# A change to a kernel

A Trainium2 kernel in Tile. Each change is traced through the code before it is run; then its result is given, and at the end why.

## The inputs

The reference program's inputs, by name, type and shape:

~~~text
x: float32 [8, 16, 256, 256]
L0_conv_weights: float32 [3, 3, 16, 8, 16]
L1_conv_base_weight: float32 [16, 16, 9, 9]
L1_conv_spline_weight: float32 [16, 16, 9, 9, 8]
L1_conv_spline_scaler: float32 [16, 16, 9, 9]
L1_conv_bias_weight: float32 [16]
L2_conv_Wq: float32 [256, 256]
L2_conv_bq: float32 [256]
L2_conv_Wk: float32 [256, 256]
L2_conv_bk: float32 [256]
L2_conv_Wv: float32 [256, 256]
L2_conv_bv: float32 [256]
L3_conv_weight: float32 [16, 16, 3, 3]
~~~

## The kernel

This version passes the check below. Parts that the changes do not touch are left out, as marked.

~~~python
import heapq
from contextlib import ExitStack
import numpy as np
import concourse.bass as bass
import concourse.tile as tile
from concourse import mybir
from concourse._compat import with_exitstack
F32 = mybir.dt.float32
AF = mybir.ActivationFunctionType
ALU = mybir.AluOpType
AX = mybir.AxisListType
PSUM = bass.MemoryType.PSUM
DRAM = bass.MemoryType.DRAM
B, C, H, W = 8, 16, 256, 256
P = 128
WP = W + 2
# ... lines 17 to 23 stand in the diff
    hi, lo = p // 16, p % 16
    fold = np.stack([h * 16 + lo[:, None] == np.arange(32)[None, :] for h in range(2)], 1)
    unfold = np.zeros((4, 2, C, 2, 4, P), np.float32)
    for h in range(2):
        for k in range(4):
            unfold[k, h, :, h, k] = np.arange(C)[:, None] == lo[None, :]
    sel = np.stack([16 * g + 8 * h + hi[:, None] == np.arange(32)[None, :] for g in range(2) for h in range(2)], 1)
    spread = np.zeros((4, 2, 2, 8, 2, 2, 8, C), np.float32)
# ... lines 32 to 35 left out
    diff = np.zeros((B, C, C, B), np.float32)
    for i in range(C):
        for a in range(B - 1):
            diff[a, i, i, a] = 1.0
            diff[B - 1, i, i, a] = -1.0
        diff[:, i, i, B - 1] = 1.0 / B
    parts = {
        "pair": 0.5 * (p[:, None] // 2 == p[None, :] // 2),
        "diff": diff.reshape(P, P),
        "fold": fold.reshape(P, 2 * 32),
        "unfold": unfold.reshape(P, 8 * P),
        "sel": sel.reshape(P, 4 * 32),
        "spread": spread.reshape(P, 4 * P),
# ... lines 49 to 61 left out
    at = 0
    cols = []
    for name, a in parts.items():
        a = np.asarray(a, np.float32)
        _CONST[name] = (at, a.shape[1])
        at += a.shape[1]
        cols.append(a)
    return np.ascontiguousarray(np.concatenate(cols, 1))
def _padding():
    z = 1.5 - np.arange(P) % 4
    d = np.abs(np.abs(z) - 2)
# ... lines 73 to 83 stand in the diff
    step = np.float32(-(np.log(10000.0) / n))
    div = np.exp(np.arange(0, n, 2, dtype=np.float32) * step).astype(np.float32)
    ang = (pos * div).astype(np.float32)
    emb = np.zeros((C * n, n), np.float32)
    emb[:, 0::2] = np.sin(ang)
    emb[:, 1::2] = np.cos(ang)
    emb = emb.reshape(C, 2, P, 2, 8, 16)
    return np.ascontiguousarray(emb.transpose(2, 1, 0, 4, 3, 5)).reshape(P, 2, C, n)
def _layout(w0, bw, sw, sc, bias, wq, bq, wk, bk, wv, bv, w3):
    w0 = w0.reshape(3, 3, C, P)
    l0 = np.zeros((2, 2, 4, C, 2, P), np.float32)
# ... lines 95 to 99 left out
    l0 = l0.reshape(2, P, 2 * P).transpose(1, 0, 2)
    sw = sw.transpose(1, 4, 2, 3, 0).reshape(C, 2, 4, 81 * C).transpose(0, 2, 1, 3).reshape(64, 2 * 81 * C)
    sw = np.concatenate([sw, sw])
    sc = np.broadcast_to(sc.transpose(1, 2, 3, 0).reshape(1, C, 1, 81 * C), (2, C, 4, 81 * C)).reshape(P, 81 * C)
    bt = bw.transpose(1, 2, 3, 0).reshape(C, 9, 3, 3, C)
    main = np.zeros((4, C, 9, 3, 2, C), np.float32)
    for ro in range(2):
        for dh in range(3):
            main[ro + dh, :, :, :, ro] = bt[:, :, dh]
    main = np.tile(main.reshape(64, 9 * 96), (2, 1))
    b1 = np.tile(bias, 8).reshape(P, 1)
    qk = np.concatenate([wq.T, wk.T], 1).reshape(2, P, 512).transpose(1, 0, 2)
# ... lines 112 to 123 stand in the diff
    def __init__(self, kind, make):
        self.kind, self.make, self.tile, self.left = kind, make, None, 0
    def __call__(self):
        if self.tile is None:
            self.tile = self.make()
        return self.tile
TIMES = [
    -169.18, -34.09, -135.29, -133.06, -176.05, -184.62, -127.56, -65.38, -81.36, -72.21, -68.03, -394.02,
# ... lines 132 to 141 left out
class _Op:
    __slots__ = ("engine", "us", "run", "lag", "mode", "bufs", "after", "left", "rank")
class _Order:
# ... lines 145 to 148 left out
    def op(self, engine, us, run, reads, writes, lag=0.0, mode=None):
        o = _Op()
        o.engine, o.us, o.run, o.lag, o.mode = engine, us, run, lag, mode
        o.after = []
        before = {}
# ... lines 154 to 156 left out
        for k in writes:
            if k in self.wrote:
                before[self.wrote[k]] = 1
            before.update(dict.fromkeys(self.read.get(k, ())))
        before.pop(o, None)
        for k in reads:
            self.read.setdefault(k, []).append(o)
# ... lines 164 to 166 left out
        for b in before:
            b.after.append(o)
        o.left = len(before)
        o.bufs = list(dict.fromkeys(k[0] for k in [*reads, *writes] if isinstance(k[0], _Buf)))
        for b in o.bufs:
            b.left += 1
        return o
    def run(self, sets):
        ready = []
        for n, ops in enumerate(sets):
            for m, o in enumerate(reversed(ops), 1):
                at = n * self.period + self.times[-m] if n else -1000.0 - m
                o.rank = (at, n, -m)
                if not o.left:
                    heapq.heappush(ready, (o.rank, o))
        while ready:
            held = []
            while True:
                rank, o = heapq.heappop(ready)
                take = {}
                for b in o.bufs:
                    if b.tile is None:
                        take[b.kind] = take.get(b.kind, 0) + 1
                if all(self.free[kind] >= n for kind, n in take.items()):
                    break
                held.append((rank, o))
            for h in held:
                heapq.heappush(ready, h)
            for b in o.bufs:
                if b.tile is None:
# ... lines 197 to 199 left out
            for b in o.bufs:
                b.left -= 1
                self.free[b.kind] += not b.left
            for a in o.after:
# ... lines 204 to 206 left out
class _Net:
    def __init__(self, ctx, tc, d, out):
        self.tc, self.nc, self.d, self.out = tc, tc.nc, d, out
        self.const = ctx.enter_context(tc.tile_pool(name="const", bufs=1))
        self.dram = ctx.enter_context(tc.tile_pool(name="scratch", bufs=1, space=DRAM))
        nc = self.nc
        nc.scalar.preload_act_table_set("natural_log_exp_and_others")
        self.k = {}
        self.constants(self.const, "pair", "diff")
        self.d0 = self.dram.tile([(H + 2) * P * WP + 16], F32, name="d0")
# ... lines 217 to 223 stand in the diff
        at = _CONST[names[0]][0]
        n = sum(_CONST[name][1] for name in names)
        ct = pool.tile([P, n], F32, name=f"ct_{first}")
        self.nc.sync.dma_start(out=ct, in_=self.d["consts"][:, at : at + n])
        for name in names:
            a, w = _CONST[name]
            self.k[name] = ct[:, a - at : a - at + w]
    def rstd(self, pool, var, name):
# ... lines 232 to 234 left out
        nc.vector.tensor_scalar(v, var, EPS, None, ALU.add)
# ... lines 236 to 241 left out
        nc.vector.tensor_scalar(t, t, -0.5, 1.5, ALU.mult, ALU.add)
        nc.vector.tensor_tensor(r, r, t, ALU.mult)
        return r
    def combine(self, pool, psum, avg, mean, var, name):
        nc = self.nc
        n = mean.shape[1]
        ps = psum.tile([P, n], F32, name=f"{name}_pm", tag="gn")
        nc.tensor.matmul(ps, avg, mean, start=True, stop=True)
        m = pool.tile([P, n], F32, name=f"{name}_m")
        nc.vector.tensor_copy(m, ps)
# ... lines 252 to 254 left out
        nc.vector.tensor_tensor(e, e, var, ALU.add)
        ps2 = psum.tile([P, n], F32, name=f"{name}_pv", tag="gn")
        nc.tensor.matmul(ps2, avg, e, start=True, stop=True)
        return m, self.rstd(pool, ps2, name)
    def by_channel(self, pool, psum, m, r, name, sel="same_lo"):
# ... lines 260 to 263 left out
        ps = psum.tile([P, 2, 8], F32, name=f"{name}_pb_{sel}", tag="gn")
        nc.tensor.matmul(ps, self.k[sel], dg, start=True, stop=True)
        out = self.const.tile([P, 2, 8], F32, name=f"{name}_bc_{sel}")
        nc.vector.tensor_copy(out, ps)
        return out
    def stats_bc(self, st, name, sels=("same_lo",)):
        nc, tc = self.nc, self.tc
        pool = self.const
        with tc.tile_pool(name=f"{name}_ps", bufs=1, space=PSUM) as psum:
            mv = pool.tile([P, 2], F32, name=f"{name}_mv")
            nc.vector.bn_aggr(mv, st.rearrange("p n s -> p (n s)"))
            m, r = self.combine(pool, psum, self.k["pair"], mv[:, 0:1], mv[:, 1:2], name)
            return [self.by_channel(pool, psum, m, r, name, sel) for sel in sels]
    def stats0(self):
# ... lines 278 to 280 left out
        with tc.tile_pool(name="s0", bufs=3) as pool, tc.tile_pool(name="s0s", bufs=1) as one:
            st = one.tile([P, n * 8, 6], F32, name="st0")
            for i in range(n):
                t = pool.tile([P, cols], F32, name="xs")
                nc.sync.dma_start(out=t, in_=x[:, i * cols : (i + 1) * cols])
                for j in range(8):
                    nc.vector.bn_stats(st[:, i * 8 + j, :], t[:, j * 512 : (j + 1) * 512])
            with tc.tile_pool(name="g0_ps", bufs=1, space=PSUM) as psum:
                mv = one.tile([P, 2], F32, name="g0_mv")
                nc.vector.bn_aggr(mv, st.rearrange("p n s -> p (n s)"))
                m, r = self.combine(one, psum, self.k["pair"], mv[:, 0:1], mv[:, 1:2], "g0")
                wd = self.const.tile([P, P], F32, name="wd")
                nc.vector.tensor_scalar(wd, self.k["diff"], r, None, ALU.mult)
                pb = psum.tile([P, 1], F32, name="g0_pb", tag="gn")
# ... lines 295 to 298 left out
    def layer0(self, wd, bd, tiles=range(TILES)):
        nc, tc = self.nc, self.tc
        xf = self.d["x"].rearrange("b c h w -> (b c) (h w)")
        last = B - 1
        with ExitStack() as st:
            one = st.enter_context(tc.tile_pool(name="l0_one", bufs=1))
            self.constants(one, "fold", "ident")
            sbuf = st.enter_context(tc.tile_pool(name="l0_sb", bufs=2))
            psum = st.enter_context(tc.tile_pool(name="l0_ps", bufs=1, space=PSUM))
# ... lines 308 to 311 left out
            stats = self.const.tile([P, 2 * TILES, 6], F32, name="st1")
# ... lines 313 to 317 left out
            ROW = P * WP
            ring = []
            for i in range(2):
                t = one.tile([P, 4, WP], F32, name=f"dn{i}")
                nc.vector.memset(t, 0.0)
                ring.append(t)
            for row in (0, H + 1):
                nc.sync.dma_start(
                    out=self.d0[row * ROW : row * ROW + ROW].rearrange("(p w) -> p w", p=P), in_=ring[0][:, 0, :]
                )
                nc.sync.dma_start(
                    out=self.x1[row and 15, :, :, row and 9, row and 1, :].rearrange("b c w -> (b c) w"),
                    in_=ring[0][:, 0, 0:W],
                )
                nc.sync.dma_start(
                    out=self.x1p[:, row and 1, :, row and H // 2, :], in_=ring[0][:, 0, 0:W]
                )
            nc.sync.dma_start(out=self.d0[(H + 2) * ROW :].unsqueeze(0), in_=ring[0][0:1, 0, 0:16])
            places = dict(io=1, kt=2, v=6, sq=2, f=2, ls=2, e=2, rs=2, s=3, pr=2, dd=4)
            banks = dict(x=3, u=2)
            order = _Order({**places, **banks}, 61.05, TIMES)
            def buf(kind, shape, name=None):
                pool = psum if kind in banks else sbuf
                n = {**places, **banks}[kind]
                return _Buf(kind, lambda: pool.tile(shape, F32, name=name or kind, tag=kind, bufs=n))
            def prepare(i, op):
                xs = buf("io", [P, 2, 512], "xs")
                t = ring[i % 2]
                def fetch():
                    nc.sync.dma_start(
                        out=xs().rearrange("p h x -> p (h x)"), in_=xf[:, i * 1024 : i * 1024 + 1024]
                    )
                op("SP", 0.5, fetch, [], [(xs, 0)], lag=6.0)
                ps = buf("x", [P, 2, 512], "pd")
                def products():
                    for h in range(2):
                        nc.tensor.matmul(ps()[:, h], wd, xs()[:, h], start=True, stop=True)
                def move():
                    nc.scalar.activation(
                        t[:, :, 1 : 1 + W], ps().rearrange("p h (r w) -> p (h r) w", w=W), AF.Identity, bias=bd
                    )
                op("PE", 1.75, products, [(xs, 0)], [(ps, 0)], mode="full")
                op("ACT", 1.1, move, [(ps, 0)], [("ring", i % 2)])
                def put():
                    at = (1 + 4 * i) * ROW
                    nc.scalar.dma_start(
                        out=self.d0[at : at + 4 * ROW].rearrange("(r p w) -> p r w", r=4, p=P), in_=t
                    )
                op("ACT", 0.1, put, [("ring", i % 2)], [("d0", i)], lag=8.0)
            def work(i):
                ops = []
                def op(*a, **k):
                    ops.append(order.op(*a, **k))
                if i + 2 < TILES:
                    prepare(i + 2, op)
                kt = [buf("kt", [P, 8 * WP]) for _ in range(2)]
                for h in range(2):
                    for dx in range(2):
                        def fetch(h=h, dx=dx):
                            at = (4 * i + 2 * h) * ROW + dx
                            nc.sync.dma_start(
                                out=kt[h]()[dx * 64 : dx * 64 + 64],
                                in_=self.d0[at : at + 4 * ROW].rearrange("(p f) -> p f", f=8 * WP),
                            )
                        op("SP", 0.5, fetch, [("d0", i), ("d0", i + 2 * h - 1)], [(kt[h], dx)], lag=6.0)
                res = buf("io", [P, 2, 512], "res")
                v = [buf("v", [P, 8, 512]) for _ in range(2)]
                def votes(h, j, g):
                    ps = buf("x", [P, 2, 512], "cv")
                    def products():
                        t = kt[h]().rearrange("p (a w) -> p a w", a=8)
                        for n in range(2):
                            a = 4 * g + 2 * n
                            nc.tensor.matmul(ps()[:, n], w[:, 0, j, :], t[:, a : a + 2, 0:W], start=True, stop=False)
                        for n in range(2):
                            a = 4 * g + 2 * n
                            at = slice(n * 64, n * 64 + 64)
                            nc.tensor.matmul(
                                ps()[:, n], w[at, 1, j, :], t[at, a : a + 2, 2 - n : 2 - n + W], start=False, stop=True
                            )
                    def move():
                        nc.scalar.copy(
                            v[h]()[:, 4 * g : 4 * g + 4, j * W : j * W + W],
                            ps().rearrange("p n (a w) -> p (n a) w", w=W),
                        )
                    op("PE", 3.2, products, [(kt[h], 0), (kt[h], 1)], [(ps, 0), (v[h], "turn")], mode="votes")
                    op("ACT", 1.1, move, [(ps, 0)], [(v[h], g, j)])
# ... lines 405 to 410 left out
                def rows(ap):
                    return ap.rearrange("p (r w) -> p r w", w=W)
                def squash(s, read):
                    n2 = buf("u", [P, P], "n2")
                    f = buf("f", [P, 4, P])
                    for h in range(2):
                        sq = buf("sq", [P, 512])
                        def square(h=h, sq=sq):
                            nc.scalar.activation(rows(sq()), s(h), AF.Square)
                        def add(h=h, sq=sq):
# ... lines 421 to 444 left out
                def factor(f, h, also=()):
                    fb = buf("x", [P, 2, 512], "fb")
                    def products():
                        for b in also:
                            b()
                        for n in range(2):
                            for j in range(2):
                                at = slice(64 * j, 64 * j + 64)
                                nc.tensor.matmul(
                                    fb()[:, j, n * P : n * P + P],
                                    unfold[at, h, 2 * j + n, :],
                                    f()[at, 3],
                                    start=True,
                                    stop=True,
                                )
                    op("PE", 0.6, products, [(f, 3)], [(fb, 0)] + [(b, "taken") for b in also], mode="r64")
                    return fb
                def logits(s, read, f, before):
                    pl = buf("u", [P, 512], "pl")
                    for h in range(2):
# ... lines 465 to 468 left out
                        for g in range(2):
# ... lines 470 to 478 left out
                            def add(h=h, g=g, n=n, pr=pr):
                                for t in range(n):
                                    at = 32 * (0, 2, 1, 3)[t]
# ... lines 482 to 543 left out
                def weighted(rs):
                    s = buf("s", [P, 2, 2, W])
                    for h in range(2):
                        def term(images, h=h):
                            rb = [buf("x", [P, 2, 512], "rb") for _ in images]
                            def products():
                                for pair, r in zip(images, rb):
                                    for n, a in enumerate(pair):
                                        g, j = a // 4, (0, 2, 1, 3)[a % 4]
                                        at = slice(32 * j, 32 * j + 32)
                                        nc.tensor.matmul(
                                            r()[:, n], spread[at, g, h, :], rs()[at], start=True, stop=True
                                        )
# ... lines 557 to 568 left out
                        def add(out, a, b, us):
# ... lines 570 to 602 left out
                for h in range(2):
# ... lines 604 to 606 left out
                    def add(h=h):
# ... lines 608 to 630 left out
            first = []
# ... lines 632 to 636 left out
    def layer1(self, bc, bc4, images=range(B), strips=range(16)):
        nc, tc = self.nc, self.tc
        with ExitStack() as st:
            one = st.enter_context(tc.tile_pool(name="l1_one", bufs=1))
# ... lines 641 to 643 left out
            psum = st.enter_context(tc.tile_pool(name="l1_ps", bufs=1, space=PSUM))
# ... lines 645 to 671 left out
            stats = one.tile([P, 8, 16, 6], F32, name="st2")
            bases_ps = [psum.tile([P, 2, W], F32, name=f"ps1_{i}") for i in range(2)]
            bufs = dict(xr=3, d=3, a=3, e=3, res=4, rs=4, y=2, sq=3)
            def make(kind, shape):
                return (psum if kind == "sq" else sbuf).tile(shape, F32, name=f"{kind}1", tag=kind, bufs=bufs[kind])
            images, strips = list(images), list(strips)
            todo = [(b, j) for b in images for j in strips]
            assert len(strips) % 2 == 0
            xrs, raws, ress, parts, to_square = {}, {}, {}, {}, {}
            rows = lambda ap: ap.rearrange("p (m w) -> p m w", w=W)
# ... lines 682 to 707 left out
            def groups(n):
# ... lines 709 to 725 left out
            def square(n):
                if to_square[n]:
                    part, q, scale = to_square[n].pop(0)
# ... lines 729 to 742 left out
            def right(n):
                b, j = todo[n]
                t = ring[n % 3]
                for (p, m), part in zip(groups(n), parts.pop(n)):
# ... lines 747 to 749 left out
                    if end is not None:
                        for kind in range(2):
                            row = t[:, kind, p, 1 : 1 + W]
# ... lines 753 to 756 left out
            def silu(n):
                b, j = todo[n]
                for k, raw in enumerate(raws.pop(n)):
# ... lines 760 to 763 left out
                    if j == 15 * k:
                        row = s[:, k, 1 : 1 + W]
# ... lines 766 to 771 left out
            def products(i, kind, q):
                j = todo[i][1]
                cur = ring[i % 3]
                both = cur[:, kind, 0:8].rearrange("p (k m) w -> p k m w", k=2)
                for dx in range(3):
                    lhs = tw[:, kind, q, dx].rearrange("p r o -> p (r o)")
                    cols = slice(dx, dx + W)
                    start = not (q or kind or dx or i % 2)
                    stop = bool(i % 2 and q and kind and dx == 2)
                    for n in range(4):
                        if n + q < 4:
                            mm(i, n, None, lhs, both[:, :, n + q, cols], start, stop)
                        else:
                            mm(i, n, 0, lhs, cur[:, kind, 4, cols], stop=stop)
                            last = cur[:, kind, 8] if j == 15 else ring[(i + 1) % 3][:, kind, 0]
                            mm(i, n, 1, lhs, last[:, cols], stop=stop)
            def silu_products(i):
                for dx in range(3):
                    for n in range(4):
                        for k in (i, i + 1):
                            half = n // 2 ^ k % 2
                            at = slice(64 * half, 64 * half + 64)
                            src = sring[k % 2 * 2 + n % 2]
                            mm(
                                k, n, None, wm[at, dx], src[at, :, dx : dx + W], bool(k % 2 and not dx), dx == 2 and not k % 2
                            )
            def evict(n):
                b, j = todo[n]
                ps, res = bases_ps[n % 2], ress.pop(n)
                y = make("y", [P, 16, 2, 16])
                for k in range(2):
                    nc.vector.scalar_tensor_tensor(
                        y[:, :, k],
                        ps[:, k].rearrange("p (n j) -> p n j", j=16),
                        b1,
                        res[:, k].rearrange("p (n j) -> p n j", j=16),
                        ALU.add,
                        ALU.add,
                    )
                nc.vector.bn_stats(stats[:, b, j, :], y.rearrange("p n k j -> p (n k j)"))
# ... lines 812 to 815 left out
                if j == 15:
                    nc.vector.bn_aggr(self.mv2[:, :, b], stats[:, b].rearrange("p n s -> p (n s)"))
            def edges(i):
                for kind in range(2):
                    for col in (0, WP - 1):
# ... lines 821 to 824 left out
            N = len(todo)
            with tc.manual_schedule():
                at1, at2 = (ring[i].rearrange("p k m w -> p (k m w)") for i in (1, 2))
                sw, sc, main = at2[:, :2592], at2[:, 2592:3888], at1[:, :864]
                ws = one.tile([P, 2, 3, 3, C], F32, name="ws")
                wf = ws.rearrange("p k h w o -> p (k h w o)")
# ... lines 831 to 843 left out
                for k in range(2):
                    part = sw[:, k * 1296 : k * 1296 + 1296]
                    (nc.vector, nc.gpsimd)[k].tensor_tensor(part, part, sc, ALU.mult)
                ps, pm = (t.rearrange("p k w -> p (k w)") for t in bases_ps)
                for k in range(2):
                    for m in range(9):
                        nc.tensor.matmul(
                            ps[:, k * 144 : k * 144 + 144],
# ... lines 852 to 860 left out
                for n in range(N + 3):
                    if n < N:
                        cubes(n)
                    if n == 0:
                        nc.vector.tensor_copy(wf, ps[:, :288])
# ... lines 866 to 868 left out
                        for k in range(2):
                            for q in range(2):
                                for h in range(2):
                                    for ro in range(2):
                                        dh = 2 * q + h - ro
                                        if 0 <= dh < 3:
                                            lanes = slice(64 * h, 64 * h + 64)
                                            nc.vector.tensor_copy(tw[lanes, k, q, :, ro, :], ws[lanes, k, dh])
# ... lines 877 to 892 left out
                    steps = self.ahead1(n, N, images, bases_ps)
                    if 1 <= n <= N:
                        for kind, q in ((0, 0), (1, 0), (0, 1), (1, 1)):
                            if (kind, q) == (1, 1) and steps and steps[0][0] == "PE":
                                steps.pop(0)[2]()
                            products(n - 1, kind, q)
                        for step in steps:
                            step[2]()
# ... lines 901 to 905 left out
    def ahead1(self, n, N, images, ps):
# ... lines 907 to 911 left out
        if 0 <= k < 8 and N > 32:
            self.patch(images[0], k % 2, k // 2 * 4, 4)
        if k == 0:
            at = iter([ps[(n + m) % 2].rearrange("p k w -> p (k w)") for m in (0, 1, 4)])
            self.bc2, self.steps = self.stats2_steps(self.small, "g2a", lambda: lambda t=next(at): t)
        slots = ((0, 2), (2, 4), (4, 5), (5, 7), (7, 9))
        return self.steps[slice(*slots[k])] if 0 <= k < len(slots) else []
    def norm_steps(self, pool, name, bank, avg, mean, var):
        nc = self.nc
        n = mean.shape[1]
        m, e, v, r, t = (pool.tile([P, n], F32, name=f"{name}_{k}") for k in "mevrt")
        p, q = bank(), bank()
        def center():
# ... lines 925 to 927 left out
            nc.vector.tensor_tensor(e, e, var, ALU.add)
# ... lines 929 to 931 left out
        def polish():
            nc.vector.tensor_tensor(t, r, r, ALU.mult)
            nc.vector.tensor_tensor(t, t, v, ALU.mult)
            nc.vector.tensor_scalar(t, t, -0.5, 1.5, ALU.mult, ALU.add)
            nc.vector.tensor_tensor(r, r, t, ALU.mult)
        return (m, r), [
            ("PE", 0.6, lambda: nc.tensor.matmul(p()[:, :n], avg, mean, start=True, stop=True), [p]),
            ("DVE", 0.8, center, [p]),
            ("PE", 0.6, lambda: nc.tensor.matmul(q()[:, :n], avg, e, start=True, stop=True), [q]),
            ("DVE", 0.2, lambda: nc.vector.tensor_scalar(v, q()[:, :n], EPS, None, ALU.add), [q]),
# ... lines 942 to 944 left out
    def stats2_steps(self, pool, name, bank):
# ... lines 946 to 951 left out
        def turn():
            for i, t in enumerate((m, r)):
# ... lines 954 to 959 left out
        return out, steps + [
            ("DVE", 0.6, turn, []),
            (
                "PE",
# ... lines 964 to 971 left out
    def stats3_steps(self, pool, name, bank):
        nc = self.nc
        mv = self.st3[1]
        e, own, dg, out, nm, bias = (
            pool.tile([P, n], F32, name=f"{name}_{k}")
            for k, n in dict(e3=P, own=2, dg=16, bc=16, nm=8, bias=8).items()
# ... lines 978 to 981 left out
        def about():
            nc.vector.tensor_tensor(e, mv[:, 0], p()[:, :P], ALU.subtract)
            nc.vector.tensor_tensor(e, e, e, ALU.mult)
            nc.vector.tensor_tensor(e, e, mv[:, 1], ALU.add)
        def columns():
            for i, a in enumerate((mv[:, 0], e)):
                nc.tensor.matmul(q()[:, i : i + 1], a, self.k["mean"][:, 0:1], start=True, stop=True)
        def turn():
            nc.vector.tensor_scalar(dg[:, 0], self.k["hi8"], m, None, ALU.mult)
            nc.vector.tensor_scalar(dg[:, 1], self.k["hi8"], r, None, ALU.mult)
        def shift():
            nc.vector.tensor_copy(out, u()[:, :16].rearrange("p (i b) -> p i b", i=2))
            nc.vector.tensor_tensor(nm, out[:, 0], out[:, 1], ALU.mult)
# ... lines 995 to 1002 stand in the diff
            ("PE", 1.2, columns, [q]),
            ("DVE", 0.2, lambda: nc.vector.tensor_copy(own, q()[:, :2]), [q]),
            *steps,
            ("DVE", 0.5, turn, []),
            (
                "PE",
                0.6,
# ... lines 1010 to 1015 left out
            ("PE", 1.1, sums, [z]),
            ("DVE", 0.2, lambda: nc.vector.tensor_copy(bias, z()[:, :8]), [z]),
        ]
    def early2(self, pool):
        self.w2 = {
            name: pool.tile(shape, F32, name=f"w2_{name}")
            for name, shape in dict(qk=[P, 2, 512], v=[P, 2, 256], bqk=[P, 512], b2v=[P, 2]).items()
        }
        self.pt = [pool.tile([P, 2, C, 8, 32], F32, name="pt0")]
        self.emb0 = pool.tile([P, 2, 256], F32, name="emb0")
        self.mv2 = pool.tile([P, 2, 8], F32, name="mv2")
        self.nc.vector.memset(self.mv2, 0.0)
        self.small = pool
# ... lines 1029 to 1035 stand in the diff
        self.nc.sync.dma_start(
            out=self.pt[b % 2][:, half, c : c + n].rearrange("p c r f -> p (c r) f"),
            in_=self.x2[b][c : c + n, :, 8 * half : 8 * half + 8].rearrange("c r h n k j -> (h n) (c r) (k j)"),
        )
    def layer2(self, images=range(B), channels=range(C)):
        nc, tc = self.nc, self.tc
        images = list(images)
        with ExitStack() as st:
            self.tpool = st.enter_context(tc.tile_pool(name="l2_t", bufs=2))
            one = st.enter_context(tc.tile_pool(name="l2_one", bufs=1))
            load = st.enter_context(tc.tile_pool(name="l2_load", bufs=2))
            mid = st.enter_context(tc.tile_pool(name="l2_mid", bufs=2))
            wqk, wv, bqk, bv = (self.w2[name] for name in ("qk", "v", "bqk", "b2v"))
            self.pt.append(one.tile([P, 2, C, 8, 32], F32, name="pt1"))
            emb = one.tile([P, 2, C, 256], F32, name="emb")
            first = load.tile([P, 8, 16, 2, 16], F32, name="res2")
            nc.sync.dma_start(out=emb[:, :, 1:4], in_=self.d["emb"][:, :, 1:4])
            nc.sync.dma_start(
                out=first.rearrange("p c n k j -> p c (n k j)"),
                in_=self.x2[images[0]][0:8].rearrange("c r h n k j -> (r h) c (n k j)"),
            )
            nc.sync.dma_start(out=emb[:, :, 4:C], in_=self.d["emb"][:, :, 4:C])
            psum = st.enter_context(tc.tile_pool(name="l2_ps", bufs=2, space=PSUM))
            stats = self.st3
            def bank():
                t = []
                def get():
                    if not t:
                        t.append(psum.tile([P, 512], F32, name="pb2", tag="po"))
                    return t[0]
                return get
            def patches(b):
                pt = self.pt[b % 2]
                for half in range(2):
                    self.patch(b, half, 0, C)
                return pt
            def rows(b, c):
                res = load.tile([P, 8, 16, 2, 16], F32, name="res2")
                nc.sync.dma_start(
                    out=res.rearrange("p c n k j -> p c (n k j)"),
# ... lines 1076 to 1084 stand in the diff
                    after = images[n + 1] if n + 1 < len(images) else None
# ... lines 1086 to 1093 stand in the diff
                            ress[after, 0] = rows(after, 0)
                        if c == 2 and n == 1:
                            last, steps = self.stats2_steps(self.small, "g2b", bank)
                            for _, _, run, _ in steps:
                                run()
                        if c == 0 and after is None:
                            self.bc3 = self.stats3(bank, "g3a")
                        if c == 6 and after is None:
                            self.first3(images[0])
# ... lines 1103 to 1115 stand in the diff
            run()
        return out
    def attend(self, mid, psum, b, c, pt, res, emb, wqk, wv, bqk, bv, bc, stats):
        nc = self.nc
        t = self.tpool.tile([P, 2, 8, 32], F32, name="t")
        nc.vector.tensor_scalar(
            t, pt[:, :, c], bc[:, 0, b, c : c + 1], bc[:, 1, b, c : c + 1], ALU.subtract, ALU.mult
        )
        t = t.rearrange("p h r f -> p h (r f)")
        nc.gpsimd.tensor_tensor(t, t, emb, ALU.add)
        qk = mid.tile([P, 2, 512], F32, name="qk")
        for k in range(2):
            ps = psum.tile([P, 512], F32, name="pqk")
            for n in range(2):
                nc.tensor.matmul(ps, t[:, n, k * P : (k + 1) * P], wqk[:, n, :], start=n == 0, stop=n == 1)
            nc.vector.tensor_tensor(qk[:, k, :], ps, bqk, ALU.add)
        pv = psum.tile([P, 2, 256], F32, name="pv")
        vt = mid.tile([P, 2, 2, 8, 2, 8], F32, name="vt")
# ... lines 1134 to 1136 left out
        for k in range(2):
            src = pv[:, k].rearrange("p (r i o s) -> p o s i r", r=8, i=2, o=2)
            for o in range(2):
                nc.scalar.activation(vt[:, k, o], src[:, o], AF.Identity, bias=bv[:, k : k + 1])
        ps = psum.tile([P, 2, 256], F32, name="psc")
        for k in range(2):
            for n in range(2):
                nc.tensor.matmul(
                    ps[:, k],
                    qk[:, n, 256 + k * P : 256 + (k + 1) * P],
                    qk[:, n, 0:256],
                    start=n == 0,
                    stop=n == 1,
                )
        a = mid.tile([P, 2, 256], F32, name="a")
        nc.scalar.activation(a, ps, AF.Sigmoid, scale=1.0 / 16.0)
        po = psum.tile([P, 2, 256], F32, name="po")
        for o in range(2):
            for k in range(2):
# ... lines 1156 to 1275 stand in the diff
    st = net.layer0(*net.stats0())
    late = ctx.enter_context(tc.tile_pool(name="late", bufs=1))
    net.constants(late, "ident", "ident3")
    net.early2(ctx.enter_context(tc.tile_pool(name="l2_early", bufs=1)))
    net.layer1(*net.stats_bc(st, "g1", ("same_lo", "same_c4")))
    net.early3(ctx.enter_context(tc.tile_pool(name="l3_early", bufs=1)))
    net.layer2()
# ... lines 1283 to 1318 left out
def kernel(**inputs):
# ... lines 1320 to 1326 left out
    out = nc.dram_tensor("out_0_dram", (B, C, H, W), F32, kind="ExternalOutput").ap()
# ... lines 1328 to 1331 left out
~~~

## The check

Each version is built for the chip and then run in the instruction-level simulator with its race detector on. The run must end, and the outputs must be finite and agree with the reference within bounds. A version can fail by a data race, a semaphore race, a deadlock, NaN or inf, wrong values, a read of memory that it has not written, or a refusal by the build. The simulator fills memory that was never written with NaN and refuses most reads of bytes that still belong to an earlier tile. Tile gives a tile its slot at its first write; tiles of one tag take their slots in the order in which the code first writes them, while other ready work may be reordered; a deadlock over slots is found when the kernel is built.

## Change 1, to the kernel above

~~~diff
--- before.py
+++ after.py
@@ -17,7 +17,6 @@
 GRID_H = 0.4
 EPS = 1e-5
 TILES = H // 4
-R3 = 6
 _CONST = {}
 def _consts():
     p = np.arange(P)
@@ -73,11 +72,11 @@
     v = np.maximum(2 - d, 0) ** 3 - 4 * np.maximum(1 - d, 0) ** 3
     return np.stack([v, v * (z > 0)], 1)
 def _ident3():
-    a = np.zeros((R3 + 2, C, 3, R3 // 2, C, 2), np.float32)
+    a = np.zeros((4, 2, C, 3, 2, C, 2), np.float32)
     for c in range(C):
-        for r in range(R3):
-            a[r + 1, c, 1, r // 2, c, r % 2] = 1.0
-    return a.reshape(P, 3 * C * R3)
+        for ro in range(2):
+            a[:, 1 - ro, c, 1, ro, c, ro] = 1.0
+    return a.reshape(P, 3 * 2 * 32)
 def _embedding():
     n = 256
     pos = np.arange(C * n, dtype=np.float32)[:, None]
@@ -112,12 +111,15 @@
     v = wv.T.reshape(2, P, 256).transpose(1, 0, 2)
     bqk = np.broadcast_to(np.concatenate([bq, bk]), (P, 512))
     b2v = bv.reshape(2, P).T
-    l3 = np.zeros((R3 + 2, C, 3, R3 // 2, C, 2), np.float32)
-    for dh in range(3):
-        for dw in range(3):
-            for ro in range(R3):
-                l3[ro + dh, :, dw, ro // 2, :, ro % 2] = w3[:, :, 2 - dh, 2 - dw].T
-    l3 = l3.reshape(P, 3 * C * R3)
+    l3 = np.zeros((4, 2, C, 3, 2, C, 2), np.float32)
+    for q in range(2):
+        for r in range(2):
+            for ro in range(2):
+                dh = 2 * q + r - ro
+                if 0 <= dh < 3:
+                    for dw in range(3):
+                        l3[:, r, :, dw, q, :, ro] = w3[:, :, 2 - dh, 2 - dw].T
+    l3 = l3.reshape(P, 3 * 2 * 32)
     made = dict(l0=l0, sw=sw, sc=sc, main=main, b1=b1, qk=qk, v=v, bqk=bqk, b2v=b2v, l3=l3)
     return {k: np.ascontiguousarray(a, np.float32) for k, a in made.items()}
 class _Buf:
@@ -217,7 +219,7 @@
         self.x1 = self.dram.tile([16, B, C, 10, 2, W], F32, name="x1")
         self.x1p = self.dram.tile([B, 2, C, H // 2 + 1, W], F32, name="x1p")
         self.x2 = [self.dram.tile([C, 8, 16, 16, 2, 16], F32, name=f"x2_{b}") for b in range(B)]
-        self.x3 = [self.dram.tile([H + 4, C, W], F32, name=f"x3_{b}") for b in range(B)]
+        self.x3 = [self.dram.tile([8, C, 16, 2, WP], F32, name=f"x3_{b}") for b in range(B)]
     def constants(self, pool, first, last=None):
         names = list(_CONST)
         names = names[names.index(first) : names.index(last or first) + 1]
@@ -995,8 +997,11 @@
             nc.vector.tensor_scalar(nm, nm, -1.0, None, ALU.mult)
         def sums():
             for q in range(4):
-                for dw in range(3):
-                    nc.tensor.matmul(z()[32 * q : 32 * q + 32, :8], self.w3[:, dw, 0], nm, start=dw == 0, stop=dw == 2)
+                at = slice(32 * q, 32 * q + 32)
+                for k in range(6):
+                    nc.tensor.matmul(
+                        z()[at, :8], self.w3[at, k // 2, k % 2], nm[at], start=k == 0, stop=k == 5
+                    )
         return (out, bias), [
             ("PE", 0.8, lambda: nc.tensor.matmul(p()[:, :P], self.k["mean"], mv[:, 0], start=True, stop=True), [p]),
             ("DVE", 0.9, about, [p]),
@@ -1029,7 +1034,7 @@
     def early3(self, pool):
         self.st3 = pool.tile([P, P, 6], F32, name="st3"), pool.tile([P, 2, P], F32, name="mv3")
         self.nc.vector.memset(self.st3[1], 0.0)
-        self.w3 = pool.tile([P, 3, R3 // 2, 32], F32, name="w3")
+        self.w3 = pool.tile([P, 3, 2, 32], F32, name="w3")
         self.nc.sync.dma_start(out=self.w3.rearrange("p d t m -> p (d t m)"), in_=self.d["l3"])
         self.small = pool
     def patch(self, b, half, c, n):
@@ -1076,9 +1081,6 @@
                     in_=self.x2[b][c : c + 8].rearrange("c r h n k j -> (r h) c (n k j)"),
                 )
                 return res
-            def wrap(b):
-                nc.sync.dma_start(out=self.x3[b][0:1], in_=self.x3[b][H : H + 1])
-                nc.sync.dma_start(out=self.x3[b][H + 1 : H + 4], in_=self.x3[b][1:4])
             pts, ress = {images[0]: self.pt[images[0] % 2]}, {(images[0], 0): first}
             with tc.manual_schedule(engines={mybir.EngineType.SP}):
                 for n, b in enumerate(images):
@@ -1086,8 +1088,6 @@
                     for c in channels:
                         if c == 1:
                             ress[b, 1] = rows(b, 8)
-                        if c == 2 and n:
-                            wrap(images[n - 1])
                         if c == 3 and after is not None:
                             pts[after] = patches(after)
                         if c == 9 and after is not None:
@@ -1103,13 +1103,10 @@
                         bc = self.bc2 if after is not None else last
                         e = self.emb0 if c == 0 else emb[:, :, c]
                         self.attend(mid, psum, b, c, pts[b], ress[b, c // 8], e, wqk, wv, bqk, bv, bc, stats)
-                self.wrap = lambda: wrap(images[-1])
     def first3(self, b):
-        self.x3s = {}
-        at = self.pt[0].rearrange("p h c r f -> p (h c r f)")
-        for i, n in enumerate((R3 // 2, 0)):
-            xs = at[:, i * 4096 : i * 4096 + 11 * WP].rearrange("p (g w) -> p g w", w=WP)
-            self.x3s[n] = self.fetch3(b, n, xs)
+        xs = self.pt[0].rearrange("p h c r f -> p (h c r f)")[:, : 24 * WP].rearrange("p (g w) -> p g w", w=WP)
+        self.fetch3(b, 0, 24, xs)
+        self.x3s = xs
     def stats3(self, bank, name):
         out, steps = self.stats3_steps(self.small, name, bank)
         for _, _, run, _ in steps:
@@ -1156,120 +1153,127 @@
                 nc.tensor.matmul(
                     po[:, o], vt[:, k, o].rearrange("p s i r -> p (s i r)"), a[:, k, :], start=k == 0, stop=k == 1
                 )
-        y = mid.tile([P, 2, 16, 16], F32, name="y2", bufs=3)
+        y = mid.tile([P, 2, WP], F32, name="y2", bufs=3)
+        rows = y[:, :, 1 : 1 + W]
         nc.vector.tensor_tensor(
-            y,
+            rows.rearrange("p o (n j) -> p o n j", j=16),
             po.rearrange("p o (n j) -> p o n j", j=16),
             res[:, c % 8].rearrange("p n k j -> p k n j"),
             ALU.add,
         )
-        y = y.rearrange("p o n j -> p o (n j)")
         i = b * C + c
-        nc.vector.bn_stats(stats[0][:, i, :], y.rearrange("p o w -> p (o w)"))
+        nc.vector.bn_stats(stats[0][:, i, :], rows)
         nc.vector.bn_aggr(stats[1][:, :, i], stats[0][:, i])
-        rows = self.x3[b][1 : 1 + H, c].rearrange("(h k r) w -> k r h w", k=2, r=8)
-        for k in range(2):
-            nc.sync.dma_start(out=rows[k], in_=y[:, k])
-    def fetch3(self, b, n, xs):
-        nc = self.nc
-        G = 11
-        g0, k = n * G, min(G, -(-H // R3) - n * G)
-        at = self.x3[b][g0 * R3, 0]
-        nc.sync.dma_start(
-            out=xs[:, :k, 1 : 1 + W],
-            in_=bass.AP(tensor=at.tensor, offset=at.offset, ap=[[W, P], [R3 * C * W, k], [1, W]]),
-        )
-        nc.gpsimd.tensor_copy(xs[:, :k, 0:1], xs[:, :k, W : W + 1])
-        nc.gpsimd.tensor_copy(xs[:, :k, WP - 1 : WP], xs[:, :k, 1:2])
-        return xs
+        nc.gpsimd.tensor_copy(y[:, :, 0:1], y[:, :, W : W + 1])
+        nc.gpsimd.tensor_copy(y[:, :, WP - 1 : WP], y[:, :, 1:2])
+        nc.sync.dma_start(out=self.x3[b][:, c].rearrange("r h k w -> r h (k w)"), in_=y.rearrange("p k w -> p (k w)"))
+    def fetch3(self, b, g, n, xs):
+        rows = self.x3[b].rearrange("r c h k w -> (r c) (h k w)")
+        at = xs.rearrange("p g w -> p (g w)")
+        for k in range(g, g + n, 8):
+            m = min(8, g + n - k)
+            if k < 32:
+                self.nc.sync.dma_start(
+                    out=at[:, (k - g) * WP : (k - g + m) * WP], in_=rows[:, k * WP : (k + m) * WP]
+                )
+            else:
+                self.nc.sync.dma_start(out=at[0:32, (k - g) * WP : (k - g + 1) * WP], in_=rows[0:32, 0:WP])
     def layer3(self, images=range(B)):
         nc, tc = self.nc, self.tc
-        groups, G, T = -(-H // R3), 11, R3 // 2
         with ExitStack() as st:
-            io = st.enter_context(tc.tile_pool(name="l3_io", bufs=4))
-            psum = st.enter_context(tc.tile_pool(name="l3_ps", bufs=6, space=PSUM))
-            w = self.w3
+            io = st.enter_context(tc.tile_pool(name="l3_io", bufs=2))
+            psum = st.enter_context(tc.tile_pool(name="l3_ps", bufs=8, space=PSUM))
             stat = dict.fromkeys(images, self.bc3)
             def bank():
                 t = []
                 def get():
                     if not t:
-                        t.append(psum.tile([P, 512], F32, name="p3b", tag="p3b", bufs=1))
+                        t.append(psum.tile([P, 512], F32, name="p3"))
                     return t[0]
                 return get
-            def fetch(b, n):
-                return self.fetch3(b, n, io.tile([P, G, WP], F32, name="x3s", bufs=8))
+            def fetch(b):
+                xs = io.tile([P, 33, WP], F32, name="x3s", bufs=3)
+                self.fetch3(b, 0, 33, xs)
+                return lambda k, g: xs[32 * k : 32 * k + 32, g : g + 2]
             def weights(b):
-                ws = io.tile([P, 3, T, 32], F32, name="ws3", bufs=2)
+                ws = io.tile([P, 3, 2, 32], F32, name="ws3")
                 nc.vector.scalar_tensor_tensor(
                     ws.rearrange("p d t m -> p (d t m)"),
-                    w.rearrange("p d t m -> p (d t m)"),
+                    self.w3.rearrange("p d t m -> p (d t m)"),
                     stat[b][0][:, 1, b : b + 1],
                     self.k["ident3"],
                     ALU.mult,
                     ALU.add,
                 )
                 return ws
-            def step(b, s, ws, xs):
-                work = [(t, s, xs[s]) for t in range(T)] + [(s, T, xs[T])]
-                n = [min(G, -(-(H - 2 * t) // R3) - q * G) for t, q, _ in work]
-                y = io.tile([P, G, W], F32, name="y3", bufs=3)
-                for g in range(0, max(n), 2):
-                    ps = psum.tile([P, 2, W], F32, name="p3s")
-                    size = [min(2, k - g) for k in n]
-                    for dw in range(3):
-                        for q, (t, _, x) in enumerate(work):
-                            if size[q] > 0:
-                                nc.tensor.matmul(
-                                    ps[32 * q : 32 * q + 32, : size[q]],
-                                    ws[:, dw, t],
-                                    x[:, g : g + size[q], dw : dw + W],
-                                    start=dw == 0,
-                                    stop=dw == 2,
-                                    skip_group_check=True,
-                                )
-                    if todo:
-                        todo.pop(0)[2]()
-                    for parts, k in self.alike(size):
-                        if k > 0:
-                            nc.vector.tensor_scalar(
-                                y[parts, g : g + k], ps[parts, :k], stat[b][1][parts, b : b + 1], None, ALU.add
+            def products(s, q, ws, xs, ps):
+                for dw in range(3):
+                    for j in range(4):
+                        k = (j + q) % 4
+                        for c in range(4):
+                            g = 8 * s + 2 * c + (j + q) // 4
+                            nc.tensor.matmul(
+                                ps[j][32 * c : 32 * c + 32].rearrange("p (g w) -> p g w", w=W),
+                                ws[32 * k : 32 * k + 32, dw, q],
+                                xs(k, g)[:, :, dw : dw + W],
+                                start=q == 0 and dw == 0,
+                                stop=q == 1 and dw == 2,
+                                skip_group_check=True,
                             )
-                for q, (t, quarter, _) in enumerate(work):
-                    yq = y[32 * q : 32 * q + 32].rearrange("(o r) g w -> r o g w", r=2)
-                    for r in range(2):
-                        at = self.out[b, 0, quarter * G * R3 + 2 * t + r]
-                        nc.scalar.dma_start(
-                            out=bass.AP(
-                                tensor=at.tensor, offset=at.offset, ap=[[H * W, C], [R3 * W, n[q]], [1, W]]
-                            ),
-                            in_=yq[r, :, : n[q]],
-                        )
+            def finish(b, s, ps):
+                y = io.tile([P, 2, 4, W], F32, name="y3", bufs=3)
+                bias = stat[b][1][:, b : b + 1]
+                for j in range(4):
+                    src = ps[j].rearrange("p (g w) -> p g w", w=W)
+                    if j % 2:
+                        nc.vector.tensor_scalar(y[:, :, j], src, bias, None, ALU.add)
+                    else:
+                        nc.scalar.activation(y[:, :, j], src, AF.Identity, bias=bias)
+                for c in range(4):
+                    for ro in range(2):
+                        row = 64 * s + 16 * c + 1 + ro
+                        n = 8 if row + 14 < H else 7
+                        yc = y[32 * c : 32 * c + 32].rearrange("(o r) g j w -> r o (g j) w", r=2)[ro]
+                        for first, m, at in ((0, n, row),) if n == 8 else ((0, 7, row), (7, 1, 0)):
+                            to = self.out[b, 0, at]
+                            (nc.scalar if c % 2 else nc.sync).dma_start(
+                                out=bass.AP(tensor=to.tensor, offset=to.offset, ap=[[H * W, C], [2 * W, m], [1, W]]),
+                                in_=yc[:, first : first + m],
+                            )
             images = list(images)
-            order = (T, 0, 1, 2)
-            xs = {(images[0], n): self.x3s.get(n) or fetch(images[0], n) for n in order}
-            self.wrap()
+            rest = io.tile([P, 9, WP], F32, name="x3r", bufs=1)
+            self.fetch3(images[0], 24, 9, rest)
+            edge = io.tile([P, 3, WP], F32, name="x3e", bufs=1)
+            nc.sync.dma_start(
+                out=edge, in_=self.x3[images[0]].rearrange("r c h k w -> (r c) (h k) w")[:, 23:26]
+            )
+            def first(k, g):
+                part = slice(32 * k, 32 * k + 32)
+                if g + 2 <= 24:
+                    return self.x3s[part, g : g + 2]
+                return edge[part, g - 23 : g - 21] if g == 23 else rest[part, g - 24 : g - 22]
+            xs = {images[0]: first}
             ws = weights(images[0])
             stat[images[-1]], todo = self.stats3_steps(self.small, "g3b", bank)
             with tc.manual_schedule():
-                for b, after in zip(images, [*images[1:], None]):
-                    for s in range(T):
-                        if after is not None:
-                            for n in order[: s + 2] if s == 0 else order[s + 1 : s + 2]:
-                                xs[after, n] = fetch(after, n)
-                        if s == 2 and after is not None:
-                            ws_after = weights(after)
-                        step(b, s, ws, {n: xs[b, n] for n in order})
-                    if after is not None:
+                for b in images[1:3]:
+                    xs[b] = fetch(b)
+                for n, b in enumerate(images):
+                    for s in (0, 2):
+                        ps = [[psum.tile([P, 512], F32, name="p3") for _ in range(4)] for _ in range(2)]
+                        for q in range(2):
+                            for k in range(2):
+                                products(s + k, q, ws, xs[b], ps[k])
+                                if q:
+                                    finish(b, s + k, ps[k])
+                                if todo:
+                                    todo.pop(0)[2]()
+                        if s == 0 and n + 1 < len(images):
+                            if n and n + 2 < len(images):
+                                xs[images[n + 2]] = fetch(images[n + 2])
+                            ws_after = weights(images[n + 1])
+                    if n + 1 < len(images):
                         ws = ws_after
-    @staticmethod
-    def alike(sizes):
-        out, at = [], 0
-        for n in range(1, len(sizes) + 1):
-            if n == len(sizes) or sizes[n] != sizes[at]:
-                out.append((slice(32 * at, 32 * n), sizes[at]))
-                at = n
-        return out
 @with_exitstack
 def net_kernel(ctx: ExitStack, tc: tile.TileContext, d: dict, out: bass.AP):
     net = _Net(ctx, tc, d, out)
~~~

### Trace

1. Hunks in order.
 - `R3` goes; `_ident3` and `l3` become 192 columns wide, 32-partition blocks with two row pairs `q`.
 - `x3[b]` becomes `[8, C, 16, 2, WP]`, with the halo columns stored.
 - `sums` contracts 32 partitions at a time.
 - `w3` becomes `[P, 3, 2, 32]`; `wrap` and `self.wrap` go.
 - `first3` loads 24 groups into `pt[0]`.
 - `attend` writes `y2` as `[P, 2, WP]`, fills the halo on GpSimd and stores it with one DMA.
 - `layer3` is rewritten: pool `l3_ps` has 8 bufs, `bank` now names its tile `p3`, and `products`, `finish`, `rest` and `edge` are new.

2. Layout of `x3`. `y2` has partition r*16+h and image row 16h+8k+r. The store goes to `[r, c, h, (k w)]`, 8*16*516 elements on both sides. `fetch3` views it as `(r c) (h k w)`, so partition r*16+c, group g=2h+k, holds row 8g+r. Group 32 is filled only on partitions 0 to 31 from group 0, which is rows 256 and 257 wrapped to 0 and 1. Every one of the 258 columns is written: 1 to 256 by the add, 0 and 257 by the two `nc.gpsimd.tensor_copy` lines, both SBUF operands. Consistent.

3. Weights. With base row 8g+2j, input row base+2q+r and output row base+1+ro give dh=2q+r-ro, as `l3` says. The centre is dh=1: ro=0 gives q=0, r=1; ro=1 gives q=1, r=0. That is `a[:, 1 - ro, c, 1, ro, c, ro]`. `sums` adds k=0..5 over (dw, q), so each `ro` receives all nine taps once. The values agree.

4. Are unwritten groups read? In `products`, g=8s+2c+(j+q)//4 is odd only for j=3, q=1, where k=0. The largest case is s=3, c=3, j=3, q=1: g=31, reading groups 31 and 32 on partitions 0 to 31, which are filled. For k=1..3 the largest is g=30. For image 0, g=22 ends at 24 inside `x3s`; g=23 uses `edge[0:2]`; g=31 uses `rest[7:9]`. All are written.

5. Output rows. `row = 64s+16c+1+ro`, eight rows at step 2. For s=3, c=3: ro=0 ends at 255, n=8; ro=1 ends at 256, so n=7 and element 7 goes to row 0. All rows are covered once.

6. PSUM bits and banks. Each `ps[j][32c:32c+32]` is one bank × quadrant, with `start` only at q=0, dw=0. The group stays open across `products(s+1, 0)`, which uses other banks. The Trainium skill's PSUM page says `first_mm` clears only that bank on the written quadrants, so nothing else is cleared. Bank j changes row tile from j to (j+1)%4 between q=0 and q=1. The 48 matmuls of the other strip lie between; the TensorE page has matmuls start and complete in program order.

7. Space. `l3_io`: `x3s` 3*34056=102168, `x3r` 9288, `x3e` 3096, `ws3` 1536, `y3` 24576, in all 140664 B, against about 126900 before. `pt0` and the other early tiles add about 48 KiB. Part of the constants is not printed, so the total cannot be formed; nothing printed reaches the limit.

8. `nc.vector.bn_stats(..., rows)` now takes a strided `[P, 2, 256]` input where a flat 512 stood. Whether the builder accepts this form is not decided by printed lines; the Trainium skill does not say.

9. Slots of `p3`. `bufs=8`, and both the strip tiles and the tiles from `bank` carry the name `p3`. One pair of strips uses 4+4=8 tiles, held from their first matmul at q=0 until `finish` after q=1. What remains for `todo`? The old code kept a separate tag `p3b` with its own buffer, which could not be held by strip tiles. That separation is gone.

10. Positions of the steps. One step is popped after each (q, k): order q0k0, q0k1, q1k0, q1k1. Numbered from 1, step 1 is `p` on PE (q0k0), 2 `about`, 3 `columns`, 4 `own`. At step 1, four strip tiles and `p` are held; `products(1, 0)` then takes three slots and its fourth tile waits for `p`. Does this already lock? `about` is on DVE and depends only on earlier work, so it can free `p` if the engines are ordered separately, as `manual_schedule(engines={...SP})` suggests. Not certain to lock here.

11. Length of `norm_steps`. Four entries are printed: PE, DVE, PE, DVE. Some are hidden. In `ahead1` the slots reach index 9 for `stats2_steps`, which is norm steps, `turn`, a PE entry and a hidden remainder. If that remainder is one DVE copy, norm has 6 entries, agreeing with three hidden lines holding two entries and the bracket. So steps 5 to 10 are norm, 11 `turn`, 12 the PE entry for `u`, 13 `shift` (its tuple lies in lines left out, but `sums` reads `nm`, so it must precede), 14 `sums`, 15 the bias copy.

12. Run. Image 0 pops 1 to 8, and image 1 at s=0 pops 9 to 12. `u` is popped at q1k1 after `finish`, when strip slots are being freed. At s=2, `products(2, 0)` takes four slots; step 13 frees `u`; `products(3, 0)` takes four, so all 8 are held. Step 14, `sums`, comes at q0k1 and first writes `z()`, a ninth tile.

13. Who frees a slot for `z`? Each held tile is last read by `finish(2)` or `finish(3)`. These need `products(2, 1)` and `products(3, 1)`, matmuls written after `sums` on PE inside `tc.manual_schedule()`, which keeps PE in the written order. `sums` waits for a slot, the slot waits for `finish`, and `finish` waits for matmuls behind `sums`. No other tile of the tag is alive: `p`, `q` and `u` were read earlier. The cycle does not depend on timing.

14. If one more or fewer entry were hidden, `sums` would land at q1k0 or q0k0 and escape, but `u` would move too: from 12 to 13 or 11, neither at q0k1. The finding therefore rests on the count in step 11, which the `slots` table supports.

15. Weighing: layout, weights, wrap rows and the PSUM bits close. The `bn_stats` form is a lesser unknown. The slot cycle at `z` would be met on every schedule keeping PE order, and would be found when the kernel is built. A deadlock is the forecast.

Verdict before the run: it deadlocks (chance of passing: 22 in 100).

### Result

The version deadlocked.

~~~text
DeadlockException: Deadlock detected!
Tile p3_44234 (needed by I-44235, InstMatmult from kernel.py::1002) is waiting for a slot of tag 'p3' (without tag= or offset=, a tile's tag is its name) of pool 'l3_ps' (bufs=8); all of that tag's slots are held by p3_44127, p3_44128, p3_44129, p3_44130, p3_44131, p3_44132, p3_44133, p3_44134.
If the tiles on a line above must be live at the same time, raise bufs= for their tag or give some of them another tag.
  line 1332, in kernel: with tile.TileContext(nc) as tc:
~~~

## Trying a fix

Steps 12 and 13 found this: `p3_44234` is the `z` tile, `p3_44127` to `p3_44134` the eight strip tiles. Ninety-six matmuls and the three instructions of `shift` fill the numbers between. A repair must place each bank step and its readers between `finish` and the next pair's tiles.

~~~diff
--- before.py
+++ after.py
@@ -1267,6 +1267,8 @@
                                 if q:
                                     finish(b, s + k, ps[k])
-                                if todo:
-                                    todo.pop(0)[2]()
+                                    if todo:
+                                        todo.pop(0)[2]()
+                                    while todo and todo[0][0] != "PE":
+                                        todo.pop(0)[2]()
                         if s == 0 and n + 1 < len(images):
                             if n and n + 2 < len(images):
~~~

Each group starts at a PE step after `finish`, when at least four slots can come free, and ends with its readers, so no bank tile waits on the next pair. The likely 15 steps form six groups, over during image 1, well before `weights(images[-1])`. Simply skipping q=0 would split `u` from `shift` across pairs. The slot cycle should be gone. The strided `bn_stats` input, a race or wrong values could still show in the simulator. Chance of passing: 77 in 100.

The patched version failed with a data race.

~~~text
PsumBankConflict: PSUM bank conflict (core 0): PE WRITE(p3_43410) and the earlier PE WRITE(p3_43410) both use PSUM bank 0, partitions 0-31, and nothing orders them: the earlier instruction is PE instruction #20455 and engine PE is only synchronized with PE instructions through #20422. PSUM collision: two Tensor Engine matmuls from different row tiles (stationary operands at SBUF partitions 0 and 32, tiling mode 32x32) write the same PSUM bank quadrant (partitions 0-31 and 0-31) without ordering. The PE array runs different row tiles of one tiling mode concurrently; on trn2 this is NRT error 1004 (PSUM_COLLISION) at 4 or more fp32 columns per matmul and silently wrong sums at 1-2 columns. Order the two with a semaphore wait, or put them on different banks. (neuron-cc's scheduler fences such pairs, in a pass concourse does not run; Tile serializes the accesses to each PSUM bank.)
[cut]
~~~

### A second try, on top of the first

The slot deadlock is gone; the race it hid now shows. The message, cut at its end, names two PE writes of `p3_43410`, bank 0, partitions 0-31, from stationary operands at partitions 0 and 32. In `products`, `k = (j + q) % 4`: bank j is written from row tile j at q=0 and from row tile (j+1)%4 at q=1. The earlier write is PE instruction 20455, yet PE is synchronized only through 20422. Step 6 trusted program order and 48 matmuls; change 1 brought these lines in, and all four banks and quadrants share the slip. A repair can supply a semaphore wait between the passes. A DVE read of each bank after q=0 waits for those matmuls, and the q=1 write waits for the read. Separate banks per q would need sixteen for two strips.

~~~diff
--- before.py
+++ after.py
@@ -1218,5 +1218,5 @@
                                 xs(k, g)[:, :, dw : dw + W],
                                 start=q == 0 and dw == 0,
-                                stop=q == 1 and dw == 2,
+                                stop=dw == 2,
                                 skip_group_check=True,
                             )
@@ -1254,4 +1254,5 @@
                 return edge[part, g - 23 : g - 21] if g == 23 else rest[part, g - 24 : g - 22]
             xs = {images[0]: first}
+            seen = io.tile([P, 4], F32, name="seen3", bufs=1)
             ws = weights(images[0])
             stat[images[-1]], todo = self.stats3_steps(self.small, "g3b", bank)
@@ -1265,4 +1266,7 @@
                             for k in range(2):
                                 products(s + k, q, ws, xs[b], ps[k])
+                                if not q:
+                                    for j in range(4):
+                                        nc.vector.tensor_copy(seen[:, j : j + 1], ps[k][j][:, 0:1])
                                 if q:
                                     finish(b, s + k, ps[k])
~~~

Column 0 on 128 partitions touches all four quadrants, so each q=1 write should wait for a reader that waited for every q=0 write of its bank. `stop` clears no bits, so q=1 still adds. The reads need only earlier PE work, so no slot cycle returns, and `seen3` adds 16 bytes before padding. Open risks are a check on the mid-sum read and the strided `bn_stats`. Chance of passing: 74 in 100.

The patched version passed the check.

The run confirms that the build gets past the slots and that `seen` closes the race; the patched version was not run on a chip. It cures both faults: the slot cycle by moving the bank steps behind `finish`, the race with real waits. The hunk `stop=dw == 2` was not tested alone. The first try's "must place" is too strong: `p` and `about` stood before `finish` and did not lock. Its 15 steps rest on left-out lines.

## Why change 1 failed

The deadlock rule comes from the message and `tc.manual_schedule()`: a first write that waits for a slot must not stand, on an engine kept in written order, before work that the freeing of that slot depends on. The kernel before the change gave `bank` its own `tag="p3b", bufs=1`.

The second rule is in the Trainium skill's PSUM page: two TensorE writes from different row tiles of one tiling mode into one bank and quadrant can collide unless software orders them. Tile adds nothing beyond queue order between two TensorE accesses to a bank of one tile. Before the change each output quadrant took matmuls whose operands, `ws[:, dw, t]` and `x`, span all 128 partitions, so no second row tile wrote it. This fault does not stop the build. Once the deadlock is mended the race detector reports it, and the patch supplies the missing wait.

On a chip. The build stops while the instructions are being ordered, so no program exists and nothing reaches a chip.

The trace in hindsight. Steps 9 to 13 decided the deadlock, with the right cause. Step 11 rested on a count of left-out lines, and the ids bear out the position it gave. Step 10's doubt about `p` is settled, since the build got past it to `sums`. Step 6 missed the second fault: it saw that bank j changes row tile, then took program order and the 48 matmuls between as enough. Different row tiles of one tiling mode that write one bank and quadrant need a wait or an explicit drain. Steps 7 and 8 left the space total and the strided `bn_stats` input open; the patched version keeps that input and passes, with a little more space in use.

To carry over. When a change merges a small helper tile into the tag of large accumulators, count the slots held at each point where the helper is first written, and where all are held check that for at least one of them neither the accumulator's last readers nor the work they wait for stands behind that write on an engine kept in written order. When matmuls from different row tiles of one tiling mode write one bank and quadrant, as when an accumulation moves to another row tile, look for a semaphore wait or an explicit drain between them or give them different banks; program order on PE is not enough.
